# A change to a kernel

A Trainium2 kernel in Tile for eight cores. Each change is traced through the code before it is run; then its result is given, and at the end why.

## The reference

~~~python
import numpy as np
import jax
import jax.numpy as jnp
def _softmax(x, axis=-1):
    return jax.nn.softmax(x, axis=axis)
def _gelu(x):
    return jax.nn.gelu(x, approximate=True)
def _silu(x):
    return jax.nn.silu(x)
def _sigmoid(x):
    return jax.nn.sigmoid(x)
def _layernorm(x, axis=-1, eps=1e-5):
    m = jnp.mean(x, axis=axis, keepdims=True)
    v = jnp.var(x, axis=axis, keepdims=True)
    return (x - m) / jnp.sqrt(v + eps)
def _scatter_add(tgt, idx, src, axis=0):
    return tgt.at[idx].add(src)
def _segment_sum(src, seg, n):
    return jax.ops.segment_sum(src, seg, n)
kernel_name = 'mk_rec_standalone_d1_rec_18f4fe'
def setup_float32(seed: int = 0):
    np.random.seed(seed)
    _w = jnp.asarray
    def _rec_inputs():
        import jax
        import jax.numpy as jnp
        _rk = jax.random.key(0)
        r_inputs = 7.22013e-05 + 1.00017 * jax.random.normal(jax.random.fold_in(_rk, 1), (4096, 32, 64), jnp.float32)
        return r_inputs
    r_inputs = _rec_inputs()
    def _L0_rec_setup():
        import jax, jax.numpy as jnp
        import numpy as np
        key = jax.random.key(0)
        k1, k2 = jax.random.split(key)
        B, F, D = (4096, 32, 64)
        P = F * (F - 1) // 2
        inputs = jax.random.normal(k1, (B, F, D), dtype=jnp.float32)
        W = jax.random.normal(k2, (P, D, D), dtype=jnp.float32) * 0.05
        return {'inputs': inputs, 'W': W}
    _L0_rec_all = _L0_rec_setup()
    _L0_rec_in = {k: v for k, v in _L0_rec_all.items() if k in ('W', )}
    del _L0_rec_all
    return {
        "r_inputs": r_inputs,
        "L0_rec_W": _L0_rec_in["W"],
    }
def reference_float32(r_inputs, L0_rec_W):
    import jax
    import jax.numpy as jnp
    def _L0_rec_ref(inputs, W):
        import jax, jax.numpy as jnp
        import numpy as np
        F = inputs.shape[1]
        idx_i, idx_j = np.triu_indices(F, k=1)
        vi = inputs[:, idx_i, :]
        vj = inputs[:, idx_j, :]
        vidots = jnp.einsum('bpd,pde->bpe', vi, W)
        return vidots * vj
    y = _L0_rec_ref(r_inputs, L0_rec_W)
    return y
def setup_inputs():
    return {k: jnp.asarray(v).astype(jnp.bfloat16) for k, v in setup_float32(0).items()}
def reference(**inputs):
    out = reference_float32(**{k: v.astype(jnp.float32) for k, v in inputs.items()})
    return jax.tree.map(lambda v: v.astype(jnp.bfloat16), out)
~~~

## The kernel

This version passes the check below.

~~~python
from concourse import mybir, masks
import concourse.bass as bass
from concourse.libnrt import PhysicalAddress
from concourse.replica_groups import get_dma_mask_from_physical, logical_to_physical_core_id
Pool = mybir.EngineType.Pool
ORDERED = {mybir.EngineType.PE, mybir.EngineType.DVE, mybir.EngineType.Activation, mybir.EngineType.SP}
MULT = mybir.AluOpType.mult
F, D, NP = 32, 64, 496
GROUP = 1024
NG = 4
CMAX = 32 * D
P0 = 20
I0 = 24
NT = F - I0
def input_shard_spec():
    return {}
def pair_off(i):
    return sum(F - 1 - q for q in range(i))
def w_off(i):
    return sum(F - 1 - q for q in range(i % 2, i, 2))
def segments(c0, c1):
    out = []
    for i in range(F - 1):
        a, b = pair_off(i) * D, pair_off(i + 1) * D
        lo, hi = max(a, c0), min(b, c1)
        if lo < hi:
            out.append((i, lo, hi))
    return out
def chunk_list(g):
    sizes = [P0] + [32] * 14 if g == 0 else [32] * 15 + [16]
    assert sum(sizes) * D == (pair_off(I0) * D if g == 0 else NP * D)
    res, p = [], 0
    for s in sizes:
        res.append((p * D, (p + s) * D))
        p += s
    return res
def kernel(tc, ins, outs):
    nc = tc.nc
    dt = mybir.dt.bfloat16
    f32 = mybir.dt.float32
    x = ins["r_inputs"][:, :, :].rearrange("b f d -> b (f d)")
    w = ins["L0_rec_W"]
    out = outs[0][:, :, :].rearrange("b q e -> b (q e)")
    with (
        tc.sbuf_pool(name="const", bufs=1) as cpool,
        tc.sbuf_pool(name="xp", bufs=2) as xpool,
        tc.sbuf_pool(name="xt", bufs=1) as xtpool,
        tc.sbuf_pool(name="st", bufs=2) as spool,
        tc.sbuf_pool(name="rb", bufs=3) as rpool,
        tc.psum_pool(name="ps", bufs=3) as ppool,
        tc.psum_pool(name="pt", bufs=2) as tpool,
    ):
        ident = cpool.tile([128, 128], dt, name="ident")
        masks.make_identity(nc, ident[:])
        wsb = cpool.tile([128, 256 * D], dt, name="wsb")
        xs0 = xpool.tile([128, 3, F * D], dt, name="xs")
        xbuf = {0: xs0}
        xflat = xs0[:].rearrange("p s c -> p (s c)")
        xlocal = [xflat[:, (4 + b) * NT * D:(5 + b) * NT * D] for b in range(8)]
        def load_w(i, q0=0, q1=None, eng=nc.sync):
            n = (F - 1 - i if q1 is None else q1) - q0
            po = pair_off(i) + q0
            wo = w_off(i) + q0
            dst = wsb[(i % 2) * 64:(i % 2) * 64 + 64, wo * D:(wo + n) * D]
            eng.dma_start(
                out=dst.rearrange("d (p e) -> d p e", e=D),
                in_=w[po:po + n, :, :].rearrange("p d e -> d p e"),
            )
        nc.sync.dma_start(out=xlocal[0], in_=x[0:128, I0 * D:F * D])
        load_w(I0)
        pid = nc.partition_id()
        def load_x(g, s, f0=0, f1=F, eng=nc.sync):
            row = g * GROUP + (pid // 2 if s == 0 else pid % 4 + 3 if s == 1 else 7) * 128
            eng.dma_start(out=xbuf[g][:, s, f0 * D:f1 * D], in_=x[bass.ds(row, 128), f0 * D:f1 * D])
        def transpose_x(xs, xT, s, m0, m1, copy=nc.scalar.copy):
            pt = tpool.tile([128, 8 * 128], dt, name="pt")
            for m in range(m0, m1):
                q = m - m0
                nc.tensor.transpose(pt[:, q * 128:(q + 1) * 128], xs[:, s, m * 128:(m + 1) * 128], ident[:])
            copy(xT[:, s, m0 * 128:m1 * 128], pt[:, 0:(m1 - m0) * 128])
        def compute(xs, xT, s, st, c0, c1):
            for i, slo, shi in segments(c0, c1):
                h = (i % 2) * 64
                base = pair_off(i) * D
                for lo in range(slo, shi, 1024):
                    hi = min(lo + 1024, shi)
                    ps = ppool.tile([128, 1024], f32, name="ps")
                    for b in range(lo, hi, 512):
                        e = min(b + 512, hi)
                        wc = w_off(i) * D + b - base
                        nc.tensor.matmul(
                            ps[:, b - lo:e - lo],
                            xT[h:h + 64, s, (i // 2) * 128:(i // 2 + 1) * 128],
                            wsb[h:h + 64, wc:wc + e - b],
                            start=True, stop=True,
                        )
                    xc = (i + 1) * D + lo - base
                    nc.vector.tensor_tensor(
                        st[:, s, lo - c0:hi - c0], ps[:, 0:hi - lo], xs[:, s, xc:xc + hi - lo], MULT
                    )
        def on(s):
            return tc.If(pid > 0 if s == 0 else (pid + 7) % 8 < 3 if s == 1 else pid == 1)
        def local_transpose(xT, b):
            pt = tpool.tile([128, 8 * 128], dt, name="pt")
            for q in range(NT // 2):
                nc.tensor.transpose(pt[:, q * 128:(q + 1) * 128], xlocal[b][:, q * 128:(q + 1) * 128], ident[:])
            dst = xT[:].rearrange("p s c -> p (s c)")[:, b * 512:b * 512 + NT * D]
            if b == 0:
                nc.vector.tensor_copy(dst, pt[:, 0:NT * D])
            else:
                nc.scalar.copy(dst, pt[:, 0:NT * D])
        def local_compute(xT, b, dst, i0, i1, ahead=None):
            for i in range(i0, i1):
                if ahead is not None and i == I0 + 2:
                    local_transpose(xT, ahead)
                h = (i % 2) * 64
                n = (F - 1 - i) * D
                wc = w_off(i) * D
                lc = (pair_off(i) - pair_off(I0)) * D
                t = b * 512 + (i - I0) // 2 * 128
                ps = ppool.tile([128, 1024], f32, name="ps")
                nc.tensor.matmul(
                    ps[:, 0:n], xT[h:h + 64, t // 2048, t % 2048:t % 2048 + 128], wsb[h:h + 64, wc:wc + n],
                    start=True, stop=True,
                )
                xc = (i + 1 - I0) * D
                nc.vector.tensor_tensor(dst[:, lc:lc + n], ps[:, 0:n], xlocal[b][:, xc:xc + n], MULT)
        def local_store(b, dst, i0=I0, i1=F - 1):
            c0, c1 = pair_off(i0) * D, pair_off(i1) * D
            lc = pair_off(I0) * D
            nc.sync.dma_start(out=out[b * 128:b * 128 + 128, c0:c1], in_=dst[:, c0 - lc:c1 - lc])
        def receive_tiles():
            near = rpool.tile([128, 3, CMAX], dt, name="near")
            mid = rpool.tile([128, 3, CMAX], dt, name="mid")
            far = rpool.tile([128, 2, CMAX], dt, name="far")
            return near, mid, far
        def local_load(b0, b1):
            nc.sync.dma_start(
                out=xflat[:, (4 + b0) * NT * D:(4 + b1) * NT * D].rearrange("p (b c) -> p b c", c=NT * D),
                in_=x[b0 * 128:b1 * 128, I0 * D:F * D].rearrange("(b p) c -> p b c", p=128),
            )
        def local_part(xT):
            near, mid, far = receive_tiles()
            dst = [near[:, 0, :], near[:, 1, :], near[:, 2, :], mid[:, 0, :], mid[:, 1, :], mid[:, 2, :],
                   far[:, 0, :], far[:, 1, :]]
            with tc.If(pid == 0):
                load_w(I0 + 1)
                local_load(1, 2)
                load_w(I0 + 2)
                load_w(I0 + 3)
                local_load(2, 4)
                local_transpose(xT, 0)
                local_compute(xT, 0, dst[0], I0, I0 + 1)
                local_store(0, dst[0], I0, I0 + 1)
                load_w(I0 + 4)
                load_w(I0 + 5)
                local_compute(xT, 0, dst[0], I0 + 1, I0 + 3)
                local_store(0, dst[0], I0 + 1, I0 + 3)
                load_w(I0 + 6)
                local_load(4, 8)
                local_transpose(xT, 1)
                local_compute(xT, 1, dst[1], I0, I0 + 2)
                local_store(1, dst[1], I0, I0 + 2)
                local_compute(xT, 0, dst[0], I0 + 3, F - 1)
                local_store(0, dst[0], I0 + 3, F - 1)
                local_compute(xT, 1, dst[1], I0 + 2, F - 1, 2)
                local_store(1, dst[1], I0 + 2, F - 1)
                for b in range(2, 8):
                    local_compute(xT, b, dst[b], I0, F - 1, b + 1 if b < 7 else None)
            return dst
        with tc.manual_schedule(engines=ORDERED):
            w_done = 1
            rounds = 0
            for g in range(NG):
                chunks = chunk_list(g)
                xT = xtpool.tile([128, 3, 16 * 128], dt, name="xT")
                xs = xbuf[g]
                if g == 0:
                    fa = P0 + 1
                    with on(0):
                        load_x(0, 0, 0, fa, nc.scalar)
                        load_w(0, 0, P0, nc.scalar)
                    for s in (1, 2):
                        with on(s):
                            load_x(0, s, 0, fa, nc.scalar)
                    warm = cpool.tile([128, 1], dt, name="warm")
                    nc.scalar.copy(warm[:], ident[:, 0:1])
                    dst = local_part(xT)
                    plan = {
                        0: ["n0", 2, "f0", "f1", "m0", 3, "n1", "n2", 4, "m1", "m2"],
                        1: [5, "n0", "f0", "f1", 6, "m0", "n1", "n2", 7, "m1", "m2"],
                    }
                m_done = 0
                for ci, (c0, c1) in enumerate(chunks):
                    n = c1 - c0
                    first = g == 0 and ci == 0
                    st = spool.tile([128, 3, CMAX], dt, name="st")
                    last_i = segments(c0, c1)[-1][0]
                    m_want = {0: 1 if first else 8, 1: 8}.get(ci, 16)
                    m_want = max(m_want, min(16, last_i // 2 + 1))
                    w_want = F - 1 if ci == len(chunks) - 1 else min(F - 1, last_i + 3)
                    def slot(s):
                        m = m_done
                        while m < m_want:
                            e = min(m + 8, m_want)
                            transpose_x(xs, xT, s, m, e, *([nc.vector.tensor_copy] if first and s == 0 else []))
                            m = e
                        if g == 0 and s == 0 and not first:
                            for i in range(w_done, w_want):
                                if i != I0:
                                    load_w(i)
                        compute(xs, xT, s, st, c0, c1)
                        if ci == 8 and g + 1 < NG:
                            if s == 0:
                                xbuf[g + 1] = xpool.tile([128, 3, F * D], dt, name="xs")
                            load_x(g + 1, s)
                    for s in range(3):
                        with on(s):
                            slot(s)
                            if first:
                                if s == 0:
                                    load_w(0, P0)
                                load_x(0, s, fa, eng=nc.scalar if s else nc.sync)
                    if first:
                        with on(0):
                            load_w(1, eng=nc.scalar)
                    if first:
                        w_want = 2
                    m_done = m_want
                    w_done = max(w_done, w_want)
                    near, mid, far = receive_tiles()
                    rounds += 1
                    with tc.collective(
                        replica_groups=[list(range(8))], shared_outs=[near[:], mid[:], far[:]], sems=4,
                        alternate_barrier_sems=True, stream=rounds % 2,
                    ) as cc:
                        near_sem, more_sem, mid_sem, far_sem = cc.sems
                        for arm in tc.SwitchCoreId([Pool], n=128):
                            rank = arm.logical % 8
                            base = arm.logical - rank
                            pas = [PhysicalAddress.from_phys(logical_to_physical_core_id(base + r)) for r in range(8)]
                            mask = [get_dma_mask_from_physical(p.phys, pas[0].phys) for p in pas]
                            cnt = [bin(m).count("1") for m in mask]
                            def send(dst, src, sem):
                                cc.remote_dma(dst, src, remote_sem=sem, pid=pas[0].pnc, routing_id=pas[0].rid,
                                              dma_engine_mask=mask[rank])
                            if rank == 0:
                                cc.wait_entry_barrier(synchronizes=[])
                                cc.wait_inc(near_sem, cnt[1], acquire=[near[:, 0, :]])
                                cc.wait_inc(more_sem, 2 * cnt[1], acquire=[near[:, 1:3, :]])
                                cc.wait_inc(mid_sem, 2 * (cnt[2] + cnt[3]), acquire=[mid[:]])
                                cc.wait_inc(far_sem, sum(cnt[4:]), acquire=[far[:]])
                            elif rank == 1:
                                for s in range(3):
                                    send(near[:, s, 0:n], st[:, s, 0:n], near_sem if s == 0 else more_sem)
                            elif rank < 4:
                                a = (rank - 2) * 64
                                send(mid[a:a + 64, 0, 0:n], st[a:a + 64, 0, 0:n], mid_sem)
                                send(mid[:, rank - 1, 0:n], st[:, 1, 0:n], mid_sem)
                            else:
                                a = (rank % 2) * 64
                                send(far[a:a + 64, rank // 2 - 2, 0:n], st[a:a + 64, 0, 0:n], far_sem)
                    with tc.If(pid == 0):
                        slots = {"n0": (near, 0, 0), "f0": (far, 0, 2), "f1": (far, 1, 3), "m0": (mid, 0, 1),
                                 "n1": (near, 1, 4), "n2": (near, 2, 7), "m1": (mid, 1, 5), "m2": (mid, 2, 6)}
                        for what in plan.get(rounds - 1, slots):
                            if what in slots:
                                buf, k, bt = slots[what]
                                r0 = g * GROUP + bt * 128
                                nc.sync.dma_start(out=out[r0:r0 + 128, c0:c1], in_=buf[:, k, 0:n])
                            else:
                                local_store(what, dst[what])
~~~

## The check

Each version is built for the chip and then run in the instruction-level simulator with its race detector on. The run must end, and the outputs must be finite and agree with the reference within bounds. A version can fail by a data race, a semaphore race, a deadlock, NaN or inf, wrong values, a read of memory that it has not written, or a refusal by the build. The simulator fills memory that was never written with NaN and refuses most reads of bytes that still belong to an earlier tile. Tile gives a tile its slot at its first write; tiles of one tag take their slots in the order in which the code first writes them, while other ready work may be reordered; a deadlock over slots is found when the kernel is built.

## Change 1, to the kernel above

~~~diff
--- before.py
+++ after.py
@@ -9,9 +9,10 @@
 GROUP = 1024
 NG = 4
 CMAX = 32 * D
-P0 = 20
+FIRST = (8, 12)
 I0 = 24
 NT = F - I0
+LOCAL = (0, 4, 7, 5, 6)
 def input_shard_spec():
     return {}
 def pair_off(i):
@@ -27,8 +28,8 @@
             out.append((i, lo, hi))
     return out
 def chunk_list(g):
-    sizes = [P0] + [32] * 14 if g == 0 else [32] * 15 + [16]
-    assert sum(sizes) * D == (pair_off(I0) * D if g == 0 else NP * D)
+    sizes = [*FIRST] + [32] * 14 + [NP - pair_off(I0)] if g == 0 else [32] * 15 + [16]
+    assert sum(sizes) == NP
     res, p = [], 0
     for s in sizes:
         res.append((p * D, (p + s) * D))
@@ -56,7 +57,8 @@
         xs0 = xpool.tile([128, 3, F * D], dt, name="xs")
         xbuf = {0: xs0}
         xflat = xs0[:].rearrange("p s c -> p (s c)")
-        xlocal = [xflat[:, (4 + b) * NT * D:(5 + b) * NT * D] for b in range(8)]
+        place = {0: 11, 4: 10, 7: 9, 6: 8, 5: 7}
+        xlocal = {b: xflat[:, k * NT * D:(k + 1) * NT * D] for b, k in place.items()}
         def load_w(i, q0=0, q1=None, eng=nc.sync):
             n = (F - 1 - i if q1 is None else q1) - q0
             po = pair_off(i) + q0
@@ -67,7 +69,8 @@
                 in_=w[po:po + n, :, :].rearrange("p d e -> d p e"),
             )
         nc.sync.dma_start(out=xlocal[0], in_=x[0:128, I0 * D:F * D])
-        load_w(I0)
+        for i in range(I0, I0 + 4):
+            load_w(i)
         pid = nc.partition_id()
         def load_x(g, s, f0=0, f1=F, eng=nc.sync):
             row = g * GROUP + (pid // 2 if s == 0 else pid % 4 + 3 if s == 1 else 7) * 128
@@ -104,27 +107,26 @@
             pt = tpool.tile([128, 8 * 128], dt, name="pt")
             for q in range(NT // 2):
                 nc.tensor.transpose(pt[:, q * 128:(q + 1) * 128], xlocal[b][:, q * 128:(q + 1) * 128], ident[:])
-            dst = xT[:].rearrange("p s c -> p (s c)")[:, b * 512:b * 512 + NT * D]
-            if b == 0:
-                nc.vector.tensor_copy(dst, pt[:, 0:NT * D])
-            else:
-                nc.scalar.copy(dst, pt[:, 0:NT * D])
-        def local_compute(xT, b, dst, i0, i1, ahead=None):
+            k = LOCAL.index(b)
+            dst = xT[:].rearrange("p s c -> p (s c)")[:, k * 512:k * 512 + NT * D]
+            (nc.vector.tensor_copy if b == 0 else nc.scalar.copy)(dst, pt[:, 0:NT * D])
+        def local_compute(xT, b, dst, i0, i1):
+            ps = ppool.tile([128, 1024], f32, name="ps")
+            at = [0, 512]
             for i in range(i0, i1):
-                if ahead is not None and i == I0 + 2:
-                    local_transpose(xT, ahead)
                 h = (i % 2) * 64
                 n = (F - 1 - i) * D
                 wc = w_off(i) * D
                 lc = (pair_off(i) - pair_off(I0)) * D
-                t = b * 512 + (i - I0) // 2 * 128
-                ps = ppool.tile([128, 1024], f32, name="ps")
+                t = LOCAL.index(b) * 512 + (i - I0) // 2 * 128
+                p = at[i % 2]
+                at[i % 2] += n
                 nc.tensor.matmul(
-                    ps[:, 0:n], xT[h:h + 64, t // 2048, t % 2048:t % 2048 + 128], wsb[h:h + 64, wc:wc + n],
+                    ps[:, p:p + n], xT[h:h + 64, t // 2048, t % 2048:t % 2048 + 128], wsb[h:h + 64, wc:wc + n],
                     start=True, stop=True,
                 )
                 xc = (i + 1 - I0) * D
-                nc.vector.tensor_tensor(dst[:, lc:lc + n], ps[:, 0:n], xlocal[b][:, xc:xc + n], MULT)
+                nc.vector.tensor_tensor(dst[:, lc:lc + n], ps[:, p:p + n], xlocal[b][:, xc:xc + n], MULT)
         def local_store(b, dst, i0=I0, i1=F - 1):
             c0, c1 = pair_off(i0) * D, pair_off(i1) * D
             lc = pair_off(I0) * D
@@ -134,100 +136,102 @@
             mid = rpool.tile([128, 3, CMAX], dt, name="mid")
             far = rpool.tile([128, 2, CMAX], dt, name="far")
             return near, mid, far
-        def local_load(b0, b1):
+        def local_load(b, n=1):
+            k = place[b]
             nc.sync.dma_start(
-                out=xflat[:, (4 + b0) * NT * D:(4 + b1) * NT * D].rearrange("p (b c) -> p b c", c=NT * D),
-                in_=x[b0 * 128:b1 * 128, I0 * D:F * D].rearrange("(b p) c -> p b c", p=128),
+                out=xflat[:, k * NT * D:(k + n) * NT * D].rearrange("p (b c) -> p b c", c=NT * D),
+                in_=x[b * 128:(b + n) * 128, I0 * D:F * D].rearrange("(b p) c -> p b c", p=128),
             )
-        def local_part(xT):
-            near, mid, far = receive_tiles()
-            dst = [near[:, 0, :], near[:, 1, :], near[:, 2, :], mid[:, 0, :], mid[:, 1, :], mid[:, 2, :],
-                   far[:, 0, :], far[:, 1, :]]
+        def local_part(xT, dst):
+            b0, b1, b2, b3, b4 = LOCAL
+            cuts = (I0, I0 + 2, I0 + 4, F - 1)
             with tc.If(pid == 0):
-                load_w(I0 + 1)
-                local_load(1, 2)
-                load_w(I0 + 2)
-                load_w(I0 + 3)
-                local_load(2, 4)
-                local_transpose(xT, 0)
-                local_compute(xT, 0, dst[0], I0, I0 + 1)
-                local_store(0, dst[0], I0, I0 + 1)
+                local_load(b1)
                 load_w(I0 + 4)
+                local_transpose(xT, b0)
+                local_compute(xT, b0, dst[b0], *cuts[0:2])
+                local_store(b0, dst[b0], *cuts[0:2])
                 load_w(I0 + 5)
-                local_compute(xT, 0, dst[0], I0 + 1, I0 + 3)
-                local_store(0, dst[0], I0 + 1, I0 + 3)
                 load_w(I0 + 6)
-                local_load(4, 8)
-                local_transpose(xT, 1)
-                local_compute(xT, 1, dst[1], I0, I0 + 2)
-                local_store(1, dst[1], I0, I0 + 2)
-                local_compute(xT, 0, dst[0], I0 + 3, F - 1)
-                local_store(0, dst[0], I0 + 3, F - 1)
-                local_compute(xT, 1, dst[1], I0 + 2, F - 1, 2)
-                local_store(1, dst[1], I0 + 2, F - 1)
-                for b in range(2, 8):
-                    local_compute(xT, b, dst[b], I0, F - 1, b + 1 if b < 7 else None)
-            return dst
+                local_compute(xT, b0, dst[b0], *cuts[1:3])
+                local_store(b0, dst[b0], *cuts[1:3])
+                local_load(b2)
+                local_load(b3, 2)
+                local_compute(xT, b0, dst[b0], *cuts[2:4])
+                local_store(b0, dst[b0], *cuts[2:4])
+                local_transpose(xT, b1)
+                for b, ahead in ((b1, b2), (b2, b3), (b3, b4), (b4, None)):
+                    local_compute(xT, b, dst[b], *cuts[0:2])
+                    if ahead is not None:
+                        local_transpose(xT, ahead)
+                    local_compute(xT, b, dst[b], *cuts[1:3])
+                    local_compute(xT, b, dst[b], *cuts[2:4])
         with tc.manual_schedule(engines=ORDERED):
             w_done = 1
             rounds = 0
+            dst = {}
+            plan = {
+                0: ["f0", "f1", "m0", "n0", "m1", "m2", "n1", "n2", 4],
+                1: ["f0", "f1", "m0", "n0", 7, "m1", "m2", "n1", "n2", 5, 6],
+            }
+            act = nc.scalar
             for g in range(NG):
                 chunks = chunk_list(g)
                 xT = xtpool.tile([128, 3, 16 * 128], dt, name="xT")
                 xs = xbuf[g]
                 if g == 0:
-                    fa = P0 + 1
+                    fa = FIRST[0] + 1
+                    p0, p1 = FIRST[0], sum(FIRST)
                     with on(0):
-                        load_x(0, 0, 0, fa, nc.scalar)
-                        load_w(0, 0, P0, nc.scalar)
+                        load_x(0, 0, 0, fa, act)
+                        load_w(0, 0, p0, act)
                     for s in (1, 2):
                         with on(s):
-                            load_x(0, s, 0, fa, nc.scalar)
+                            load_x(0, s, 0, fa, act)
+                    with on(0):
+                        load_w(0, p0, p1, act)
+                        load_x(0, 0, fa, F, act)
+                    for s in (1, 2):
+                        with on(s):
+                            load_x(0, s, fa, F, act)
                     warm = cpool.tile([128, 1], dt, name="warm")
-                    nc.scalar.copy(warm[:], ident[:, 0:1])
-                    dst = local_part(xT)
-                    plan = {
-                        0: ["n0", 2, "f0", "f1", "m0", 3, "n1", "n2", 4, "m1", "m2"],
-                        1: [5, "n0", "f0", "f1", 6, "m0", "n1", "n2", 7, "m1", "m2"],
-                    }
+                    act.copy(warm[:], ident[:, 0:1])
+                    sts = [spool.tile([128, 3, CMAX], dt, name="st") for _ in FIRST]
+                    dst = {b: sts[k // 3][:, k % 3, :] for k, b in enumerate(LOCAL)}
+                    local_part(xT, dst)
                 m_done = 0
                 for ci, (c0, c1) in enumerate(chunks):
                     n = c1 - c0
-                    first = g == 0 and ci == 0
-                    st = spool.tile([128, 3, CMAX], dt, name="st")
+                    start = g == 0 and ci < len(FIRST)
+                    part = g == 0 and ci == len(chunks) - 1
+                    st = sts[ci] if start else spool.tile([128, 3, CMAX], dt, name="st")
                     last_i = segments(c0, c1)[-1][0]
-                    m_want = {0: 1 if first else 8, 1: 8}.get(ci, 16)
-                    m_want = max(m_want, min(16, last_i // 2 + 1))
-                    w_want = F - 1 if ci == len(chunks) - 1 else min(F - 1, last_i + 3)
+                    m_want = 1 if g == 0 and ci == 0 else min(16, 4 * (ci + 1))
+                    assert part or m_want > last_i // 2
+                    w_want = F - 1 if ci >= len(chunks) - 2 else 2 if start else min(F - 1, last_i + 3)
                     def slot(s):
                         m = m_done
                         while m < m_want:
                             e = min(m + 8, m_want)
-                            transpose_x(xs, xT, s, m, e, *([nc.vector.tensor_copy] if first and s == 0 else []))
+                            transpose_x(xs, xT, s, m, e, nc.vector.tensor_copy if m == 0 and start else act.copy)
                             m = e
-                        if g == 0 and s == 0 and not first:
+                        if g == 0 and s == 0 and ci > 0:
+                            if ci == 1:
+                                load_w(0, p1, None, act)
                             for i in range(w_done, w_want):
-                                if i != I0:
-                                    load_w(i)
+                                if not I0 <= i < I0 + 4:
+                                    load_w(i, eng=act)
                         compute(xs, xT, s, st, c0, c1)
                         if ci == 8 and g + 1 < NG:
                             if s == 0:
                                 xbuf[g + 1] = xpool.tile([128, 3, F * D], dt, name="xs")
-                            load_x(g + 1, s)
-                    for s in range(3):
-                        with on(s):
+                            load_x(g + 1, s, eng=act)
+                    for s in range(1 if part else 3):
+                        with (tc.If(pid > 1) if part else on(s)):
                             slot(s)
-                            if first:
-                                if s == 0:
-                                    load_w(0, P0)
-                                load_x(0, s, fa, eng=nc.scalar if s else nc.sync)
-                    if first:
-                        with on(0):
-                            load_w(1, eng=nc.scalar)
-                    if first:
-                        w_want = 2
-                    m_done = m_want
-                    w_done = max(w_done, w_want)
+                    m_done = max(m_done, m_want)
+                    if ci > 0:
+                        w_done = max(w_done, w_want)
                     near, mid, far = receive_tiles()
                     rounds += 1
                     with tc.collective(
@@ -246,24 +250,30 @@
                                               dma_engine_mask=mask[rank])
                             if rank == 0:
                                 cc.wait_entry_barrier(synchronizes=[])
-                                cc.wait_inc(near_sem, cnt[1], acquire=[near[:, 0, :]])
-                                cc.wait_inc(more_sem, 2 * cnt[1], acquire=[near[:, 1:3, :]])
-                                cc.wait_inc(mid_sem, 2 * (cnt[2] + cnt[3]), acquire=[mid[:]])
+                                if part:
+                                    cc.wait_inc(mid_sem, cnt[2] + cnt[3], acquire=[mid[:, 0, :]])
+                                else:
+                                    cc.wait_inc(near_sem, cnt[1], acquire=[near[:, 0, :]])
+                                    cc.wait_inc(more_sem, 2 * cnt[1], acquire=[near[:, 1:3, :]])
+                                    cc.wait_inc(mid_sem, 2 * (cnt[2] + cnt[3]), acquire=[mid[:]])
                                 cc.wait_inc(far_sem, sum(cnt[4:]), acquire=[far[:]])
                             elif rank == 1:
-                                for s in range(3):
+                                if part:
+                                    cc.wait_entry_barrier(synchronizes=[])
+                                for s in range(0 if part else 3):
                                     send(near[:, s, 0:n], st[:, s, 0:n], near_sem if s == 0 else more_sem)
                             elif rank < 4:
                                 a = (rank - 2) * 64
                                 send(mid[a:a + 64, 0, 0:n], st[a:a + 64, 0, 0:n], mid_sem)
-                                send(mid[:, rank - 1, 0:n], st[:, 1, 0:n], mid_sem)
+                                if not part:
+                                    send(mid[:, rank - 1, 0:n], st[:, 1, 0:n], mid_sem)
                             else:
                                 a = (rank % 2) * 64
                                 send(far[a:a + 64, rank // 2 - 2, 0:n], st[a:a + 64, 0, 0:n], far_sem)
                     with tc.If(pid == 0):
                         slots = {"n0": (near, 0, 0), "f0": (far, 0, 2), "f1": (far, 1, 3), "m0": (mid, 0, 1),
                                  "n1": (near, 1, 4), "n2": (near, 2, 7), "m1": (mid, 1, 5), "m2": (mid, 2, 6)}
-                        for what in plan.get(rounds - 1, slots):
+                        for what in ["f0", "f1", "m0"] if part else plan.get(rounds - 1, slots):
                             if what in slots:
                                 buf, k, bt = slots[what]
                                 r0 = g * GROUP + bt * 128
~~~

### Trace

1. Hunks in order.
- Constants: `P0` becomes `FIRST = (8, 12)`; `LOCAL = (0, 4, 7, 5, 6)` is new.
- `chunk_list`: g 0 gains a last chunk.
- `place`/`xlocal`: five 512-column areas of xs0.
- Head: `load_w(24..27)` runs on every core.
- `local_transpose`: xT offset by `LOCAL.index(b)`.
- `local_compute`: one `ps` tile per call, offsets from `at`.
- `local_load`, `local_part`: new order; results go to `dst` in `sts` (tag st), not near/mid/far.
- Main loop: x and W loads on `act`, new `m_want`, `w_want`, `start`, `part`.
- Collective: in `part`, near_sem and more_sem are unused and rank 1 only waits at the barrier.
- Stores: a short list in `part`.

2. Chunk arithmetic. pair_off(24) = 744 − 276 = 468. Sizes for g 0 are 8 + 12 + 14·32 + 28 = 496, so the assert holds and there are 17 chunks. The conditional expression covers the whole left sum. For g > 0, 15·32 + 16 = 496. The last chunk has n = 28·64 = 1792 ≤ CMAX 2048.

3. Do the local areas overlap or overrun? xflat has 6144 columns. Area 11 ends at 6144; areas 7 to 11 are distinct. `local_load(b3, 2)` has b = 5, k = 7: block 5 goes to area 7 and block 6 to area 8, as `place` says. Blocks 4 and 7 go to areas 10 and 9. Every area is loaded before its transpose. The unconditional load of area 11 is overwritten on core 1 by `load_x(0, 2, fa, F)`, a later write to the same tile, which Tile orders.

4. xT on core 0: k·512 for k 0..4, the last at 2048..2560, read as `t // 2048` = 1 and `t % 2048` from 0 to 384. Each 128-column piece stays inside one s plane. i = 30 gives (6)//2 = 3, the last transposed piece.

5. PSUM packing. `at = [0, 512]`, a 2-bank tile.
- Cut 24..26: i 24 takes 0..448, i 25 takes 512..896.
- Cut 26..28: 0..320 and 512..768.
- Cut 28..31: i 28 takes 0..192, i 29 takes 512..640, i 30 takes 192..256.

Can different row tiles share a bank? Even i uses h = 0 and bank 0; odd i uses h = 64 and bank 1, so no two row tiles share one. The Trainium skill's PSUM page warns that `first_mm` clears bits over the whole bank; i 30 does this to i 28's bits, but both are single matmuls, data stays, and nothing accumulates later. A collision of the matmul for i 30 with the vector read for i 28 is in one tile and one bank, where Tile serializes the two engines. Pools still total 3·2 + 2·1 = 8 banks.

6. Tag st has two slots. First writes are `sts[0]` (b0), then `sts[1]` (block 5), then ci 2's tile. Blocks 0, 4, 7 lie in sts[0], planes 0, 1, 2; blocks 5, 6 in sts[1], planes 0, 1. Could ci 2 wait on a reader written after it? The last readers are `local_store` 4 in round 0 and 7, 5, 6 in round 1, from `plan[1]`; both bodies precede ci 2. No slot cycle. Could ci 0's compute overwrite block 0's results? That write runs under `pid > 0`, the local write under `pid == 0`, so on no core do both execute.

7. W availability.
- ci 0 needs pairs 0..8: `load_w(0, 0, p0, act)`.
- ci 1 needs 8..20: `load_w(0, p0, p1, act)`.
- ci 1 loads 20..31, then i = 1, because w_done is 1 and w_want is 2.
- ci 0 does not advance w_done (`if ci > 0`), so i = 1 is not skipped.
- ci 2 covers pairs 20..52, i 0 and 1; it loads 2 and 3.
- ci 14 ends at pair 436 with last_i 20 (pair_off(20) = 430), loading through 22.
- ci 15 ends at 468 with last_i 23; w_want is 31, so it loads 23, 28, 29, 30 before its compute.
- The part chunk finds 24..27 from the head and 28..30 from ci 15. Core 0 loads 28..30 inside `local_part`, each before the cut that uses it: 28 and 29 for the last cut, 30 too.

8. x availability: ci 0 reads features 1..8 and transposes m = 0; fa = 9 covers this. The remaining features are loaded before ci 1. m_want is 1, 8, 12, 16, and for later groups 4, 8, 12, 16. From 1 to 8 is one pass of 7 pieces. ci 3 onward has 16 > 15, so the assert holds; early chunks have last_i of only a few. The closure reads m_done before it is updated, so each s transposes the same range.

9. `load_x(g + 1, s, eng=act)` now sits in the ordered Activation stream. Its tile replaces xs of g − 1, whose last readers come earlier in the program, so Activation waits on nothing behind itself. W loads target bytes not read earlier on that core except 28..30 on core 0, where the guard is false.

10. Part round, traced. `pid > 1` computes s = 0: cores 2, 3 block 1; 4, 5 block 2; 6, 7 block 3. Ranks 2, 3 send 64 rows each to mid plane 0; rank 0 waits `cnt[2] + cnt[3]`. Ranks 4..7 send far halves; the wait is `sum(cnt[4:])`. Rank 1 sends none, and neither near_sem nor more_sem is waited on, so counts match. Stores read f0, f1, m0 only, all acquired. Near and mid planes 1, 2 are neither written nor read.

11. Barrier in that round. Does rank 1 run ahead? It executes `cc.wait_entry_barrier(synchronizes=[])`, so its barrier increments are consumed as rank 0's are. It leaves the round as a sender would after its barrier. The inner behaviour of the collective, such as whether a `shared_outs` tile without an acquire is accepted, is not in the printed lines.

12. Output cover for pairs ≥ 468: local blocks 0, 4, 7, 5, 6 plus part blocks 1, 2, 3, all eight. Block 0 is stored in three cuts 24–26, 26–28, 28–31; the other four once whole, 1792 columns. Below 468, rounds 0 to 15 store all eight slots; both plan lists name eight. Regions are disjoint.

13. Legality: `act` DMAs are plain copies; `act.copy` and `tensor_copy` read PSUM and write SBUF. Tile sizes and tags are unchanged, so SBUF does not grow.

14. Weighing. No definite fault was met. The riskiest new access is the reuse of the st tiles for core 0's results; it is closed by the stores of 4, 7, 5, 6 in rounds 0 and 1, ahead of the first write at ci 2. What remains open is the partial collective with an unused near tile. The forecast is that the version will pass.

Verdict before the run: it passes the check (chance of passing: 83 in 100).

### Result

The version passed the check.

## Why change 1 passed

A near version read memory that it had not written, or went out of bounds:

~~~text
concourse.bass_interp.WorkerFailure: Worker process crashed during simulation: 3 (exit code 1), 4 (exit code 1), 5 (exit code 1), 7 (exit code 1), 8 (exit code 1)
Worker 3 raised RuntimeError: Attempt to read data for sbuf tensor wsb_120 (id: 7) accessed memory that's uninitialized
(The other workers' errors are in this exception's `raised`, and on stderr.)
~~~

From that version to this one:

~~~diff
--- before.py
+++ after.py
@@ -209,5 +209,5 @@
                     m_want = 1 if g == 0 and ci == 0 else min(16, 4 * (ci + 1))
                     assert part or m_want > last_i // 2
-                    w_want = I0 if ci >= len(chunks) - 2 else 2 if start else min(I0, last_i + 3)
+                    w_want = F - 1 if ci >= len(chunks) - 2 else 2 if start else min(F - 1, last_i + 3)
                     def slot(s):
                         m = m_done
@@ -220,5 +220,6 @@
                                 load_w(0, p1, None, act)
                             for i in range(w_done, w_want):
-                                load_w(i, eng=act)
+                                if not I0 <= i < I0 + 4:
+                                    load_w(i, eng=act)
                         compute(xs, xT, s, st, c0, c1)
                         if ci == 8 and g + 1 < NG:
~~~

The weakest place is who fills `wsb` for i 28 to 30 on the cores other than 0. The head runs `for i in range(I0, I0 + 4): load_w(i)` on every core and fills 24 to 27 only. `local_part` loads 28, 29 and 30, but inside `tc.If(pid == 0)`.

On the rest, the single source is the loop `range(w_done, w_want)`. At ci 15, `w_done` is 23 and `w_want` is `F - 1` = 31, so with the guard `if not I0 <= i < I0 + 4` it loads 23, 28, 29 and 30. The part chunk, pairs 468 to 496, then reads i 24 to 30.

The near version caps `w_want` at `I0` = 24, so at ci 15 only 23 is loaded. Its message, uninitialized data in sbuf tensor `wsb_120`, fits that. The message names no instruction; likely the reader is the matmul for i 28 in the part chunk, which runs under `pid > 1`.

The rule is the check's: a matmul's read of unwritten memory fails. The missing write is plain in the code.

The trace in hindsight. The forecast was right. Step 7 decided it: it recounts `w_done` 23 and `w_want` 31 at ci 15 and finds 23, 28, 29, 30 loaded before the part chunk reads them. Recounted, no step that bears on the outcome is false. Step 13 is too broad in one clause: `act.copy(warm[:], ident[:, 0:1])` reads SBUF, not PSUM, which is legal all the same.

Step 14 calls the reuse of the st tiles the riskiest access, whereas the near run broke on `wsb`, which step 7 had already closed. Step 11 rests on unseen lines for how a barrier-only rank 1 and an unacquired `near` tile are treated; the pass settles that for the simulator and build only, nothing on a chip was run.

To carry over. When weight loads are split between an unconditional head, a one-core branch and a bounded loop, list for each core which loader writes every index before its first read, and recount the loop's bound against the last index used.
